# Two transformer layers with causal attention, ternary feed-forward and routed experts

A Trainium2 kernel in raw Bass, and a series of changes to it. Each change is traced through the code, then its result is given.

The kernel keeps the 2048-token activations in SBUF and runs blocks for weight preparation, layer norms, attention, routing and experts, with hand-placed semaphores ordering the engines inside each block. In `attention`, `heads` walks 4 batches and 16 heads on every compute engine. PE projects through `a_ps`, forms causal scores in `s_ps`, transposes probabilities through `t_ps` and accumulates outputs in `o_ps`. ACT and DVE evacuate most PSUM results as two fp16 parts, DVE finds the row maxima, ACT takes the exponentials and GpSimd normalises them. Per-head buffers such as `qT`, `p` and `pT` alternate between two copies, and waits computed from the batch and head numbers, some offset by starting increments, guard each reuse.

## The inputs

The reference program's inputs, by name, type and shape:

~~~text
L0_attn_hidden_states: float32 [4, 512, 256]
L0_attn_Wq: float32 [3072, 256]
L0_attn_Wkva: float32 [128, 256]
L0_attn_kv_a_norm_weight: float32 [64]
L0_attn_Wkvb: float32 [4096, 64]
L0_attn_Wo: float32 [256, 2048]
L0_attn_cos: float32 [1, 64]
L0_attn_sin: float32 [1, 64]
L0_ffn_weight: float32 [256, 256]
L0_ffn_rram_variation: float32 [256, 256]
L1_attn_W_K: float32 [16, 128, 256]
L1_attn_W_Q: float32 [16, 128, 256]
L1_attn_W_V: float32 [16, 128, 256]
L1_attn_W_O: float32 [256, 2048]
L1_ffn_gate_weight: float32 [128, 256]
L1_ffn_gate_up_proj: float32 [48, 192, 256]
L1_ffn_down_proj: float32 [48, 256, 96]
L1_ffn_old_to_new: int32 [128]
~~~

## The kernel

This version passes the check below. Parts that the changes do not touch are left out, as marked.

~~~python
from contextlib import ExitStack
import numpy as np
import concourse.bass as bass
from concourse import mybir
F32 = mybir.dt.float32
F16 = mybir.dt.float16
BF16 = mybir.dt.bfloat16
I32 = mybir.dt.int32
U32 = mybir.dt.uint32
ALU = mybir.AluOpType
ACT = mybir.ActivationFunctionType
X = mybir.AxisListType.X
P = 128
T, D = 2048, 256
NT = T // P
S, B = 512, 4
TPB = S // P
KD = D // P
H = 16
NOPE, ROPE, LORA, DV = 128, 64, 64, 128
E_OLD, E, INTER, CAP, TOPK = 128, 48, 96, 96, 8
SLOTS = E * CAP
W_SCALE = 1024.0
P_SCALE = 4096.0
O_SCALE = 16.0
FREE = 1
Q_AT = {3: 0, 2: 512, 0: 896, 1: 1024}
K_AT = {0: 0, 1: 512, 3: 896, 2: 1024}
CAUSAL = 1280
def dyn(start, size):
    return bass.ds(start, size)
class Chain:
    def __init__(self, eng, done, start, per):
        self.eng, self.done, self.start, self.per, self.n = eng, done, start, per, 0
    def link(self, ins, spare=None):
        self.n += 1
        ins.then_inc(self.done, 1)
        self.eng.wait_ge(self.done, self.start + self.n)
        if spare is not None:
            self.eng.memset(spare, 0.0)
    def end(self):
        assert self.n == self.per, self.n
def prepare(nc, d, G, sem, sb, ps):
# ... lines 44 to 48 left out
    ZR = 12
    with ExitStack() as c, nc.Block("prepare") as block:
# ... lines 51 to 62 left out
        def _(sp):
            sp.dma_start(w[:, :, :], d["ffn_wT"].rearrange("(k p) o -> p k o", p=P)).then_inc(loaded_w, 16)
            sp.dma_start(rram[:, :, :], d["rramT"].rearrange("(k p) o -> p k o", p=P)).then_inc(loaded_w, 16)
            sp.dma_start(gate[:, :], d["gate_w"]).then_inc(loaded_g, 16)
            sp.dma_start(o2n_i[:, :], d["o2n"]).then_inc(loaded_g, 16)
            sp.dma_start(G["x"][:, :].rearrange("p (t d) -> p t d", d=D), d["x"].rearrange("(t p) d -> p t d", p=P)).then_inc(loaded_x, 16)
            sp.wait_ge(zero_ready, 1)
            for table in ("scratch_a", "scratch_b"):
                rows = d[table].rearrange("(a p r) d -> a p (r d)", p=P, r=ZR)
                for i in range(SLOTS // (P * ZR)):
                    sp.dma_start(rows[i], zero[:, :]).then_inc(scratch, 16)
            sp.wait_ge(scratch, 16 * 2 * SLOTS // (P * ZR))
            sp.wait_ge(loaded_x, 16)
        @block.gpsimd
        def _(pool):
            for t, v in ((G["ident"], 0.0), (G["ident_h"], 0.0), (G["ident_b"], 0.0), (G["mask_b"], 0.0),
                         (G["tri_b"], 1.0), (G["ones_b"], 1.0), (ones, 1.0)):
                pool.memset(t[:, :], v).then_inc(zeroed, 1)
            pool.wait_ge(zeroed, 7)
            for t in (G["ident"], G["ident_h"], G["ident_b"]):
                pool.affine_select(out=t[:, :], in_=t[:, :], compare_op=ALU.not_equal, fill=1.0, base=0,
                                   pattern=[[-1, P]], channel_multiplier=1).then_inc(consts, 1)
            pool.affine_select(out=G["mask_b"][:, :], in_=G["mask_b"][:, :], compare_op=ALU.is_ge, fill=-1e30,
                               base=0, pattern=[[-1, P]], channel_multiplier=1).then_inc(consts, 1)
            pool.affine_select(out=G["tri_b"][:, :], in_=G["tri_b"][:, :], compare_op=ALU.is_ge, fill=0.0,
                               base=0, pattern=[[1, P]], channel_multiplier=-1).then_inc(consts, 1)
            pool.iota(cols[:, :], pattern=[[1, E]], base=0, channel_multiplier=0,
                      allow_small_or_imprecise_dtypes=True).then_inc(consts, 1)
        @block.scalar
        def _(act):
            act.wait_ge(gate_mm, 1)
            act.activation(G["gate"][:, :, 0, :], gp[:, 0:KD, :], ACT.Copy, scale=W_SCALE).then_inc(gate_hi, 1)
        @block.tensor
        def _(pe):
            pe.wait_ge(picked, 1)
            for k in range(KD):
                pe.matmul(gp[:, k, :], gate[:, k * P:(k + 1) * P], sel[:, :], start=True, stop=True)
            pe.matmul(gp[:, KD, :], ones[:, :], sel[:, :], start=True, stop=True).then_inc(gate_mm, 1)
        @block.vector
        def _(dve):
            ch = Chain(dve, chain, 0, 10)
            dve.memset(zero[:, :], 0.0).then_inc(zero_ready, 1)
            dve.wait_ge(loaded_g, 32)
            dve.wait_ge(consts, 6)
            ch.link(dve.tensor_copy(o2n[:, :], o2n_i[:, :]))
            dve.tensor_scalar(sel[:, :], cols[:, :], o2n[:, 0:1], None, ALU.is_equal).then_inc(picked, 1)
            dve.wait_ge(loaded_w, 32)
            ch.link(dve.tensor_scalar(sign[:, :, :], w[:, :, :], 0.2, None, ALU.is_gt))
            ch.link(dve.scalar_tensor_tensor(sign[:, :, :], w[:, :, :], -0.2, sign[:, :, :], ALU.is_lt, ALU.subtract))
            ch.link(dve.scalar_tensor_tensor(w[:, :, :], sign[:, :, :], -0.6, rram[:, :, :], ALU.mult, ALU.add))
            for part in range(3):
                ch.link(dve.tensor_copy(G["ffn_w"][:, :, part, :], w[:, :, :]))
                if part < 2:
                    ch.link(dve.tensor_tensor(w[:, :, :], w[:, :, :], G["ffn_w"][:, :, part, :], ALU.subtract))
            dve.wait_ge(gate_hi, 1)
            dve.scalar_tensor_tensor(G["gate"][:, :, 1, :], gp[:, 0:KD, :], W_SCALE, G["gate"][:, :, 0, :],
                                     ALU.mult, ALU.subtract)
            ch.link(dve.tensor_scalar(G["absent"][:, :], gp[:, KD, :], 0.5, -3e38, ALU.is_lt, ALU.mult))
            ch.end()
def absorb(nc, d, G, sem, sb, ps):
# ... lines 123 to 127 left out
    HPB = 4
    with ExitStack() as c, nc.Block("absorb") as block:
# ... lines 130 to 143 left out
        def _(sp):
            sp.dma_start(cs[:, 0:1], d["cos"].rearrange("a r -> r a")).then_inc(loaded["rope"], 16)
            sp.dma_start(cs[:, 1:2], d["sin"].rearrange("a r -> r a")).then_inc(loaded["rope"], 16)
            sp.dma_start(kpe[:, :], d["kpe_w"]).then_inc(loaded["rope"], 16)
            sp.dma_start(kva[:, :, :], d["kvaT"].rearrange("(k p) l -> p k l", p=P)).then_inc(loaded["kva"], 16)
            sp.dma_start(G["c_norm"][:, :], d["c_norm"]).then_inc(loaded["kva"], 16)
            kvb = d["kvb"].rearrange("(h r) l -> r h l", r=NOPE + DV)
            sp.dma_start(wq[:, :, :], d["wq"].rearrange("(h r) i -> r h i", r=NOPE + ROPE)[0:NOPE]).then_inc(loaded["wq"], 16)
            sp.dma_start(wk[:, :, :], kvb[0:NOPE]).then_inc(loaded["wk"], 16)
            sp.dma_start(wpe[:, :, :], d["wpeT"].rearrange("(k p) q -> p k q", p=P)).then_inc(loaded["wpe"], 16)
            sp.dma_start(wv[:, :, :], kvb[NOPE:NOPE + DV]).then_inc(loaded["wv"], 16)
            sp.dma_start(wo[:, :, :], d["woT"].rearrange("(h r) o -> r h o", r=DV)).then_inc(loaded["wo"], 16)
        @block.gpsimd
        def _(pool):
            pool.memset(swap[:, :], 0.0).then_inc(swap0, 1)
            pool.wait_ge(swap0, 1)
            half = ROPE // 2
            pool.affine_select(out=swap[:, :], in_=swap[:, :], compare_op=ALU.not_equal, fill=-1.0, base=half,
                               pattern=[[-1, ROPE]], channel_multiplier=1).then_inc(swap0, 1)
            pool.wait_ge(swap0, 2)
            pool.affine_select(out=swap[:, :], in_=swap[:, :], compare_op=ALU.not_equal, fill=1.0, base=-half,
                               pattern=[[-1, ROPE]], channel_multiplier=1).then_inc(swap1, 1)
        @block.tensor
        def _(pe):
# ... lines 168 to 185 left out
            for g in range(H // 4):
# ... lines 187 to 191 left out
                last.then_inc(filled, 1)
        def nope(g, part):
            return q_w[:, :, part, g * HPB * P:(g + 1) * HPB * P].rearrange("p k (h c) -> p k h c", h=HPB)[:, :, :, 0:LORA]
        def rope(k, part):
            return q_w[:, k, part, :].rearrange("p (h c) -> p h c", h=H)[:, :, LORA:P]
        def raw_rope(k):
            return wpe[:, k, :].rearrange("p (h c) -> p h c", h=H)
        @block.scalar
        def _(act):
            act.wait_ge(loaded["wpe"], 16)
            for k in range(KD):
                act.activation(rope(k, 0), raw_rope(k), ACT.Copy, scale=W_SCALE)
            act.wait_ge(loaded["kva"], 32)
            act.activation(kv_w[:, :, 0, 0:LORA], kva[:, :, :], ACT.Copy, scale=W_SCALE)
            act.wait_ge(pe_mm, 1)
            act.activation(kv_w[:, :, 0, LORA:P], rp[:, 1:3, :], ACT.Copy, scale=W_SCALE).then_inc(high, 1)
            for g in range(H // HPB):
                act.wait_ge(filled, g + 1)
                for k in range(KD):
                    last = act.activation(nope(g, 0)[:, k], bank[g][:, k * 256:(k + 1) * 256].rearrange("p (h c) -> p h c", h=HPB),
                                          ACT.Copy, scale=W_SCALE)
                last.then_inc(high, 1)
            for g in range(H // 4):
                act.wait_ge(filled, 4 + g + 1)
                act.activation(vo_w[:, 2 * g:2 * g + 2, 0, :], bank[g][:, :].rearrange("p (a o) -> p a o", a=2),
                               ACT.Copy, scale=W_SCALE).then_inc(high, 1)
        @block.vector
        def _(dve):
# ... lines 220 to 223 left out
            dve.scalar_tensor_tensor(rot[:, :], G["ident"][0:ROPE, 0:ROPE], cs[:, 0:1], rot[:, :],
                                     ALU.mult, ALU.add).then_inc(rot_made, 1)
            dve.wait_ge(rot_mm, 1)
            dve.tensor_copy(rr[:, :], rp[0:ROPE, 0, :]).then_inc(rot_sq, 1)
# ... lines 228 to 246 left out
def tiles(nc, d, G, sem, sb, ps, tag, ffn=False, latent=False, route=False):
    def s(name, used=True):
        return sem(f"{tag}_{name}") if used else None
    W = TPB * D
# ... lines 251 to 263 left out
    LN_CHAIN, FFN_CHAIN = 2, 2
    with ExitStack() as c, nc.Block(f"tiles_{tag}") as block:
# ... lines 266 to 284 left out
        if route:
# ... lines 286 to 301 left out
            CHAIN = 20
        def h_of(g):
            return h[:, dyn(g * W, W)] if route else h[:, :]
        @block.gpsimd
        def _(pool):
            pool.memset(minus_half[:, :], -0.5).then_inc(consts, 1)
            if route:
                pool.iota(first_slot[:, :, :], pattern=[[0, TPB], [CAP, E]], base=0, channel_multiplier=0,
                          allow_small_or_imprecise_dtypes=True).then_inc(consts, 1)
            pool.wait_ge(consts, 1 + int(route))
            with pool.Fori(0, norms * B) as n:
                pool.wait_ge(stat_ready, n + 1)
                pool.tensor_tensor(rstd[:, :], var[:, :], minus_half[:, :], ALU.pow).then_inc(rstd_ready, 1)
            if route:
                for t in range(NT):
                    if t % TPB == 0:
                        pool.wait_ge(idx_ready, FREE + t // TPB + 1)
                    for k in range(TOPK):
                        at = t * TOPK + k
                        pool.indirect_dma_start(
                            out=d["scratch_a"], out_offset=bass.IndirectOffsetOnAxis(ap=G["slot"][:, at:at + 1], axis=0),
                            in_=h[:, t * D:(t + 1) * D], in_offset=None, bounds_check=SLOTS - 1,
                            oob_is_err=False).then_inc(scattered, 16)
                pool.wait_ge(scattered, 16 * NT * TOPK)
        @block.scalar
        def _(act):
            act.sem_inc(h_turned, FREE)
            if ffn:
                with act.Fori(0, B) as g:
                    act.wait_ge(q_turned, g + 1)
                    act.activation(qT[:, :, :], q_ps[:, :, :], ACT.Copy).then_inc(qT_ready, 1)
            with act.Fori(0, B) as g:
                act.wait_ge(h_ready, g + 1)
                act.wait_ge(h_turned, FREE + g)
                act.activation(h_parts[:, 0, :], h_of(g), ACT.Copy).then_inc(h_hi, 1)
                act.wait_ge(h_turned, FREE + g + 1)
                act.activation(hT[:, 0, :, dyn(g * S, S)], turn_ps[:, 0, :, :], ACT.Copy).then_inc(hT_a, 1)
            if latent:
                with act.Fori(0, B) as g:
                    act.wait_ge(c_ready, FREE + g + 1)
                    act.activation(G["c"][:, dyn(g * TPB, TPB), 0, :], ckv[:, :, :], ACT.Copy).then_inc(c_hi, 1)
                    act.wait_ge(k_turned, g + 1)
                    act.activation(G["kT"][:, :, dyn(g * S, S)], k_ps[:, :, :], ACT.Copy).then_inc(kT_ready, 1)
            if route:
                with act.Fori(0, B) as g:
                    act.wait_ge(top_ready, g + 1)
                    for j in range(TPB):
                        last = act.activation(prob[:, j, :], logit[:, j, :], ACT.Exp, bias=ntop[:, j:j + 1])
                    last.then_inc(e_ready, 1)
# ... lines 351 to 421 left out
        def _(dve):
            def layernorm(g, turn, done):
                ch = Chain(dve, chain, turn * LN_CHAIN, LN_CHAIN)
                for j in range(TPB):
# ... lines 426 to 429 left out
                ch.link(last)
                dve.tensor_scalar(var[:, :], mv[:, :, 1], 1e-5, None, ALU.add).then_inc(stat_ready, 1)
                dve.wait_ge(rstd_ready, turn + 1)
                for j in range(TPB):
                    at = j * D
# ... lines 435 to 439 left out
            if ffn:
                ffn_chain = s("ffn_chain")
                with dve.Fori(0, B) as g:
                    layernorm(g, g, ffn_chain)
                    dve.wait_ge(ffn_chain, g * FFN_CHAIN + 1)
                    dve.tensor_scalar(above[:, :], h_of(g), 0.33, None, ALU.is_gt).then_inc(ffn_chain, 1)
                    dve.wait_ge(ffn_chain, g * FFN_CHAIN + 2)
                    dve.scalar_tensor_tensor(q[:, dyn(g * W, W)], h_of(g), -0.33, above[:, :],
                                             ALU.is_lt, ALU.subtract).then_inc(q_ready, 1)
                with dve.Fori(0, B) as g:
                    dve.wait_ge(y_ready, g + 1)
                    dve.scalar_tensor_tensor(x[:, dyn(g * W, W)], y_ps[:, :], -0.25, x[:, dyn(g * W, W)],
                                             ALU.mult, ALU.add).then_inc(x_added, 1)
                dve.wait_ge(x_added, FREE + B)
            with dve.Fori(0, B) as g:
                layernorm(g, g + B * int(ffn), h_ready)
                dve.wait_ge(h_hi, g + 1)
                dve.wait_ge(h_ready, g + 1)
                dve.tensor_tensor(h_parts[:, 1, :], h_of(g), h_parts[:, 0, :], ALU.subtract).then_inc(h_lo, 1)
                dve.wait_ge(h_turned, FREE + g + 1)
                dve.tensor_copy(hT[:, 1, :, dyn(g * S, S)], turn_ps[:, 1, :, :]).then_inc(hT_v, 1)
            if latent:
                latent_chain = s("latent_chain")
                dve.sem_inc(c_lo, FREE)
                with dve.Fori(0, B) as g:
# ... lines 465 to 470 left out
                    ch.end()
                    dve.tensor_scalar(var[:, :], var[:, :], 1 / LORA, 1e-6, ALU.mult, ALU.add).then_inc(stat_ready, 1)
                    dve.wait_ge(rstd_ready, g + 1 + B * (1 + int(ffn)))
                    for j in range(TPB):
                        last = dve.scalar_tensor_tensor(ckv[:, j, 0:LORA], ckv[:, j, 0:LORA], rstd[:, j:j + 1],
# ... lines 476 to 478 left out
                    dve.tensor_tensor(G["c"][:, dyn(g * TPB, TPB), 1, :], ckv[:, :, :],
                                      G["c"][:, dyn(g * TPB, TPB), 0, :], ALU.subtract).then_inc(c_lo, 1)
            if route:
                zeroed = s("sum_zeroed")
# ... lines 483 to 485 left out
                with dve.Fori(0, B) as g:
# ... lines 487 to 494 left out
                    ch.link(last)
                    dve.tensor_scalar(ntop[:, :], top[:, :, 0], -1.0, None, ALU.mult).then_inc(top_ready, 1)
                    ch.link(dve.tensor_scalar(edge[:, :], top[:, :, TOPK - 1], -1e38, None, ALU.max))
                    for j in range(TPB):
# ... lines 499 to 529 left out
                    dve.scalar_tensor_tensor(G["slot"][:, dyn(g * TPB * TOPK, TPB * TOPK)], flat, -1.0, late[:, :],
                                             ALU.add, ALU.add).then_inc(idx_ready, 1)
                    ch.end()
def experts(nc, d, G, sem, sb, ps, tag):
    def s(name):
        return sem(f"{tag}_{name}")
    EC = 4
    NCH = E // EC
    SW = 256
# ... lines 539 to 542 left out
    CHAIN = 3
    with ExitStack() as c, nc.Block(f"experts_{tag}") as block:
# ... lines 545 to 559 left out
        def _(sp):
            def load(n, par):
                for m in range(EC):
                    sp.dma_start(gu[par][:, m], gu_d[n, :, m]).then_inc(loaded[par], 16)
                sp.dma_start(dn[par][:, :, :], dn_d[n]).then_inc(loaded[par], 16)
                sp.dma_start(xs[par][:, :, :], xs_d[n]).then_inc(loaded[par], 16)
            load(0, 0)
            load(1, 1)
            for n in range(NCH):
                sp.wait_ge(y_ready, FREE + n + 1)
                sp.dma_start(ys_d[n], ys[n % 2][:, :, :]).then_inc(stored[n % 2], 16)
                if n + 2 < NCH:
                    load(n + 2, n % 2)
            for par in range(2):
                sp.wait_ge(stored[par], 16 + 16 * NCH // 2)
        LOADS = 16 * (EC + 2)
        @block.tensor
        def _(pe):
            def turn(it, n, par):
                pe.wait_ge(loaded[par], LOADS * (it + 1))
                pe.wait_ge(xT_ready, FREE + n)
                for m in range(EC):
                    for k in range(KD):
                        last = pe.transpose(t_ps[:, m, k * CAP:(k + 1) * CAP], xs[par][:, m, k * P:(k + 1) * P],
                                            G["ident"][0:CAP, 0:CAP])
                last.then_inc(turned, 1)
# ... lines 586 to 617 left out
        def _(act):
            with act.Fori(0, NCH) as n:
                act.wait_ge(turned, n + 1)
                act.activation(xT[:, :, :], t_ps[:, :, 0:KD * CAP], ACT.Copy).then_inc(xT_ready, 1)
                act.wait_ge(gu_mm, n + 1)
                act.activation(e[:, :, :], gu_ps[0:INTER, :, 0:CAP], ACT.Exp, scale=-1.0).then_inc(e_ready, 1)
        @block.vector
        def _(dve):
            for par in range(2):
                dve.sem_inc(stored[par], 16)
            with dve.Fori(0, NCH // 2) as it:
                for par in range(2):
                    n = it * 2 + par
                    ch = Chain(dve, chain, n * CHAIN, CHAIN)
                    dve.wait_ge(e_ready, n + 1)
                    ch.link(dve.tensor_scalar(e[:, :, :], e[:, :, :], 1.0, None, ALU.add))
                    ch.link(dve.reciprocal(e[:, :, :], e[:, :, :]))
                    ch.link(dve.tensor_tensor(e[:, :, :], gu_ps[0:INTER, :, 0:CAP], e[:, :, :], ALU.mult))
                    dve.tensor_tensor(hid[:, :, :], gu_ps[0:INTER, :, CAP:2 * CAP], e[:, :, :], ALU.mult).then_inc(h_ready, 1)
                    ch.end()
                    dve.wait_ge(y_mm, n + 1)
                    dve.wait_ge(stored[par], 16 * (it + 1))
                    dve.tensor_copy(ys[par][:, :, :], y_ps[0:CAP, :, :]).then_inc(y_ready, 1)
    NB = 4
    gathered = [s(f"gathered{i}") for i in range(NB)]
    cleared, combined, cchain = s("cleared"), s("combined"), s("combine_chain")
    with ExitStack() as c, nc.Block(f"combine_{tag}") as block:
        y = [sb(f"y{i}", [P, TOPK, D], F32, c) for i in range(NB)]
        @block.gpsimd
        def _(pool):
            pool.wait_ge(cleared, NB)
            for t in range(NT):
                if t >= NB:
                    pool.wait_ge(combined, t - NB + 1)
                for k in range(TOPK):
                    at = t * TOPK + k
                    pool.indirect_dma_start(
                        out=y[t % NB][:, k, :], out_offset=None, in_=d["scratch_b"],
                        in_offset=bass.IndirectOffsetOnAxis(ap=G["slot"][:, at:at + 1], axis=0),
                        bounds_check=SLOTS - 1, oob_is_err=False).then_inc(gathered[t % NB], 16)
        @block.vector
        def _(dve):
            for i in range(NB):
                dve.memset(y[i][:, :, :], 0.0).then_inc(cleared, 1)
            with dve.Fori(0, NT // NB) as it:
                for i in range(NB):
                    dve.wait_ge(gathered[i], 16 * TOPK * (it + 1))
                    at = (it * NB + i) * D
                    for k in range(TOPK):
                        xt = G["x"][:, dyn(at, D)]
                        ins = dve.scalar_tensor_tensor(xt, y[i][:, k, :], G["slot_w"][:, dyn((it * NB + i) * TOPK + k, 1)],
                                                       xt, ALU.mult, ALU.add)
                        if k < TOPK - 1:
                            ins.then_inc(cchain, 1)
                            dve.wait_ge(cchain, (it * NB + i) * (TOPK - 1) + k + 1)
                    ins.then_inc(combined, 1)
def load_l1(nc, d, G, sem, sb, ps, c):
# ... lines 675 to 679 left out
    with ExitStack() as c1, nc.Block("load_l1") as block:
# ... lines 681 to 687 left out
        def _(sp):
            for i in range(4):
                if i >= 2:
                    sp.wait_ge(low, i - 1)
                sp.dma_start(view[i], src[i]).then_inc(raw_in[i], 16)
        @block.scalar
        def _(act):
            for i in range(4):
                act.wait_ge(raw_in[i], 16)
                act.activation(parts[i][:, :, 0, :], view[i], ACT.Copy, scale=W_SCALE).then_inc(high, 1)
        @block.vector
        def _(dve):
            for i in range(4):
                dve.wait_ge(high, i + 1)
                dve.scalar_tensor_tensor(parts[i][:, :, 1, :], view[i], W_SCALE, parts[i][:, :, 0, :],
                                         ALU.mult, ALU.subtract).then_inc(low, 1)
def attention(nc, d, G, sem, sb, ps, tag, latent):
    def s(name):
        return sem(f"{tag}_{name}")
    NPROJ = 1 if latent else 3
    NO = H // 2 if latent else H
    scale = (NOPE + ROPE if latent else DV) ** -0.5
    proj_mm, proj_hi, proj_done = s("proj_mm"), s("proj_hi"), s("proj_done")
    s_mm, max_ready, exp_done, rinv_ready, p_ready = s("scores_mm"), s("max_ready"), s("exp_done"), s("rinv_ready"), s("p_ready")
    turned, t_hi, t_done = s("p_turned"), s("pT_hi"), s("pT_done")
    o_mm, o_hi, o_done, y_mm, y_done = s("o_mm"), s("o_hi"), s("o_done"), s("y_mm"), s("y_done")
    v_ready = s("v_ready") if latent else None
    hT = G["hT"]
    order = (3, 2, 0, 1)
    PIECES = 4
    HALVES = 2
    QUERY, KEYS, VALUES = range(3)
    def proj_count(b, h, which):
        if latent:
            return b * H + h
        if which == VALUES:
            return b * 3 * H + (2 * H + h if isinstance(h, int) and h >= H - 2 else h * 3 + 6)
        return b * 3 * H + ((2 * h if isinstance(h, int) and h < 2 else h * 3 - 2) + which)
    with ExitStack() as c, nc.Block(f"attention_{tag}") as block:
        qT = [sb(f"qT{i}", [P, 2, S], F16, c) for i in range(2)]
        if latent:
            v = [sb("v_batch", [P, TPB, 2, LORA], F16, c)] * 2
        else:
            kTh = [sb(f"kTh{i}", [P, 2, S], F16, c) for i in range(2)]
            v = [sb(f"v{i}", [P, TPB, 2, P], F16, c) for i in range(2)]
        p = [sb(f"p{i}", [P, CAUSAL], F32, c) for i in range(2)]
        pT = [sb(f"pT{i}", [P, 2, CAUSAL], F16, c) for i in range(2)]
        nmax = [sb(f"nmax{i}", [P, TPB], F32, c) for i in range(2)]
        scaled = sb("scaled", [P, 2], F32, c)
        total = [sb(f"total{i}", [P, TPB], F32, c) for i in range(2)]
        rinv = [sb(f"rinv{i}", [P, TPB], F32, c) for i in range(2)]
        oT = sb("oT", [P, NO, 2, S], F16, c)
        s_ps = ps("s_ps", [P, 1536], F32, c)
        t_ps = ps("pt_ps", [P, 1536], F32, c)
        o_ps = ps("o_ps", [P, S], F32, c)
        a_ps = ps("a_ps", [P, S], F32, c)
        def heads(eng, step, finish, start):
            with eng.Fori(0, B) as b:
                start(b)
                step(b, 0, 0)
                step(b, 1, 1)
                with eng.Fori(2, H - 2, 2) as h:
                    step(b, h, 0)
                    step(b, h + 1, 1)
                step(b, H - 2, 0)
                step(b, H - 1, 1)
                finish(b)
        def inner(h):
            return not isinstance(h, int)
        @block.tensor
        def _(pe):
            def project(b, h, par, which):
                pe.wait_ge(proj_done, FREE + proj_count(b, h, which))
                tok = dyn(b * S, S)
                if which != VALUES:
                    w = G["q_w"] if latent else (G["w_q"], G["w_k"])[which]
                    for k in range(KD):
                        for a, x in ((0, 0), (0, 1), (1, 0)):
                            last = pe.matmul(a_ps[:, :], w[:, k, a, dyn(h * P, P)], hT[:, k, x, tok],
                                             start=k + a + x == 0, stop=k * a == 1)
                else:
                    for j in range(TPB):
                        for k in range(KD):
                            for a, x in ((0, 0), (0, 1), (1, 0)):
                                last = pe.matmul(a_ps[:, j * P:(j + 1) * P], hT[:, k, a, dyn(b * S + j * P, P)],
                                                 G["w_v"][:, k, x, dyn(h * P, P)], start=k + a + x == 0, stop=k * a == 1)
                last.then_inc(proj_mm, 1)
            def scores(b, h, par):
                n = b * H + h
                pe.wait_ge(proj_done, FREE + proj_count(b, h, QUERY if latent else KEYS) + 1)
                if not inner(h) and h == 0:
                    pe.wait_ge(y_done, FREE + b)
                for i, upto in zip(order, (1, 3, 3, 4)):
                    pe.wait_ge(exp_done, n * PIECES + upto)
                    cols = (i + 1) * P
                    here = s_ps[:, Q_AT[i]:Q_AT[i] + cols]
                    for e, (a, x) in enumerate(((0, 0), (0, 1), (1, 0))):
                        keys = G["kT"][:, x, dyn(b * S, cols)] if latent else kTh[par][:, x, 0:cols]
                        last = pe.matmul(here, qT[par][:, a, i * P:(i + 1) * P], keys, start=e == 0, stop=e == 2)
                        if e == 0:
                            pe.matmul(s_ps[:, Q_AT[i] + i * P:Q_AT[i] + cols], G["ident_b"][:, :], G["mask_b"][:, :],
                                      start=False, stop=False)
                    last.then_inc(s_mm, 1)
            def turn(b, h, par):
                n = b * H + h
                pe.wait_ge(p_ready, n * PIECES + PIECES)
                for half, tiles in enumerate(((0,), (1, 3, 2))):
                    pe.wait_ge(t_done, n * HALVES + half + 1)
                    for j in tiles:
                        for i in range(j, TPB):
                            at = K_AT[j] + (i - j) * P
                            last = pe.transpose(t_ps[:, at:at + P], p[par][:, Q_AT[i] + j * P:Q_AT[i] + (j + 1) * P],
                                                G["ident"][:, :])
                    last.then_inc(turned, 1)
            def outputs(b, h, pars):
                pe.wait_ge(t_done, (b * H + h) * HALVES + 2 * HALVES)
                if not latent:
                    pe.wait_ge(proj_done, FREE + proj_count(b, h, VALUES) + 1)
                pe.wait_ge(o_done, FREE + b * NO + ((h >> 1) if latent else h))
                rows = P // len(pars)
                for j in range(TPB):
                    for e, (a, x) in enumerate(((0, 0), (0, 1), (1, 0))):
                        for side, par in enumerate(pars):
                            last = pe.matmul(o_ps[side * rows:(side + 1) * rows, j * P:S], v[par][:, j, a, :],
                                             pT[par][:, x, K_AT[j]:K_AT[j] + (TPB - j) * P],
                                             start=j + e == 0, stop=j == TPB - 1 and e == 2)
                last.then_inc(o_mm, 1)
            def step(b, h, par):
                if not inner(h) and h == 0:
                    for which in range(1 if latent else 2):
                        project(b, h, par, which)
                scores(b, h, par)
                if inner(h) or h < H - 1:
                    project(b, h + 1, 1 - par, QUERY)
                if latent and par == 1 and (inner(h) or h >= 3):
                    outputs(b, h - 2, (0, 1))
                if inner(h) or h >= 1:
                    turn(b, h - 1, 1 - par)
                if latent:
                    return
                if inner(h) or h < H - 1:
                    project(b, h + 1, 1 - par, KEYS)
                if inner(h) or h >= 2:
                    outputs(b, h - 2, (par,))
                if inner(h) or h >= 1:
                    project(b, h - 1, 1 - par, VALUES)
            def finish(b):
                turn(b, H - 1, 1)
                if not latent:
                    project(b, H - 1, 1, VALUES)
                    outputs(b, H - 2, (0,))
                outputs(b, H - 1, (0, 1) if latent else (1,))
                pe.wait_ge(o_done, FREE + (b + 1) * NO)
                w = G["vo_w"] if latent else G["w_o"]
                for i in range(TPB):
                    for m in range(NO):
                        for a, x in ((0, 0), (0, 1), (1, 0)):
                            last = pe.matmul(s_ps[:, i * D:(i + 1) * D], oT[:, m, a, i * P:(i + 1) * P], w[:, m, x, :],
                                             start=m + a + x == 0, stop=m == NO - 1 and a == 1)
                last.then_inc(y_mm, 1)
            def start(b):
                if latent:
                    pe.wait_ge(v_ready, b + 1)
            for free in (proj_done, o_done, y_done):
                pe.sem_inc(free, FREE)
            pe.sem_inc(exp_done, PIECES)
            pe.sem_inc(t_done, HALVES)
            heads(pe, step, finish, start)
        def proj_out(par, which):
            if which == QUERY:
                return (lambda part: qT[par][:, part, :]), a_ps[:, :]
            if which == KEYS:
                return (lambda part: kTh[par][:, part, :]), a_ps[:, :]
            return (lambda part: v[par][:, :, part, :]), a_ps[:, :].rearrange("p (j d) -> p j d", j=TPB)
        def proj_scale(which):
            return (scale if which == QUERY else 1.0) / W_SCALE
        def o_part(at, part):
            return oT[:, at, part, :] if isinstance(at, int) else oT[:, dyn(at, 1), part, :].rearrange("p a c -> p (a c)")
        def step_of(project, scored, turn, inverse, outputs):
            def step(b, h, par):
                if not inner(h) and h == 0:
                    for which in range(1 if latent else 2):
                        project(b, h, par, which)
                scored(b, h, par)
                if inner(h) or h < H - 1:
                    project(b, h + 1, 1 - par, QUERY)
                if latent and par == 1 and (inner(h) or h >= 3):
                    outputs(b, h - 2)
                inverse(b, h, par)
                if inner(h) or h >= 1:
                    turn(b, h - 1, 1 - par)
                if latent:
                    return
                if inner(h) or h < H - 1:
                    project(b, h + 1, 1 - par, KEYS)
                if inner(h) or h >= 2:
                    outputs(b, h - 2)
                if inner(h) or h >= 1:
                    project(b, h - 1, 1 - par, VALUES)
            def finish(b):
                turn(b, H - 1, 1)
                if not latent:
                    project(b, H - 1, 1, VALUES)
                    outputs(b, H - 2)
                outputs(b, H - 1)
            return step, finish
        @block.scalar
        def _(act):
            def project(b, h, par, which):
                act.wait_ge(proj_mm, proj_count(b, h, which) + 1)
                to, src = proj_out(par, which)
                act.activation(to(0), src, ACT.Copy, scale=proj_scale(which)).then_inc(proj_hi, 1)
            def exps(b, h, par):
                for i, upto in zip(order, (1, 3, 3, 4)):
                    act.wait_ge(max_ready, (b * H + h) * PIECES + upto)
                    cols = (i + 1) * P
                    act.activation(p[par][:, Q_AT[i]:Q_AT[i] + cols], s_ps[:, Q_AT[i]:Q_AT[i] + cols], ACT.Exp,
                                   bias=nmax[par][:, i:i + 1], accum_out=total[par][:, i:i + 1]).then_inc(exp_done, 1)
            def turn(b, h, par):
                n = b * H + h
                for half, (lo, hi) in enumerate(((0, 512), (512, CAUSAL))):
                    act.wait_ge(turned, n * HALVES + half + 1)
                    act.activation(pT[par][:, 0, lo:hi], t_ps[:, lo:hi], ACT.Copy).then_inc(t_hi, 1)
            def outputs(b, h):
                at = (h >> 1) if latent else h
                act.wait_ge(o_mm, b * NO + at + 1)
                act.activation(o_part(at, 0), o_ps[:, :], ACT.Copy, scale=O_SCALE / P_SCALE).then_inc(o_hi, 1)
            def start(b):
                if latent:
                    act.wait_ge(y_mm, FREE + b)
                    act.activation(v[0][:, :, :, :], G["c"][:, dyn(b * TPB, TPB), :, 0:LORA], ACT.Copy).then_inc(v_ready, 1)
            act.sem_inc(y_mm, FREE)
            heads(act, *step_of(project, exps, turn, lambda b, h, par: None, outputs), start)
        @block.vector
        def _(dve):
            def project(b, h, par, which):
                dve.wait_ge(proj_hi, proj_count(b, h, which) + 1)
                to, src = proj_out(par, which)
                dve.scalar_tensor_tensor(to(1), src, proj_scale(which), to(0), ALU.mult, ALU.subtract).then_inc(proj_done, 1)
            def maxima(b, h, par):
                n = b * H + h
                for i, upto in zip(order, (1, 3, 3, 4)):
                    dve.wait_ge(s_mm, n * PIECES + upto)
                    dve.tensor_reduce(nmax[par][:, i:i + 1], s_ps[:, Q_AT[i]:Q_AT[i] + (i + 1) * P], X, ALU.max,
                                      negate=True).then_inc(max_ready, 1)
            def inverse(b, h, par):
                dve.wait_ge(exp_done, (b * H + h) * PIECES + 2 * PIECES)
                dve.reciprocal(rinv[par][:, :], total[par][:, :]).then_inc(rinv_ready, 1)
            def turn(b, h, par):
                n = b * H + h
                for half, (lo, hi) in enumerate(((0, 512), (512, CAUSAL))):
                    dve.wait_ge(t_hi, n * HALVES + half + 1)
                    dve.tensor_tensor(pT[par][:, 1, lo:hi], t_ps[:, lo:hi], pT[par][:, 0, lo:hi],
                                      ALU.subtract).then_inc(t_done, 1)
            def outputs(b, h):
                at = (h >> 1) if latent else h
                dve.wait_ge(o_hi, b * NO + at + 1)
                dve.scalar_tensor_tensor(o_part(at, 1), o_ps[:, :], O_SCALE / P_SCALE, o_part(at, 0), ALU.mult,
                                         ALU.subtract).then_inc(o_done, 1)
            step, last_outputs = step_of(project, maxima, turn, inverse, outputs)
            def finish(b):
                last_outputs(b)
                dve.wait_ge(y_mm, FREE + b + 1)
                dve.scalar_tensor_tensor(G["x"][:, dyn(b * TPB * D, TPB * D)], s_ps[:, 0:TPB * D], 1 / (W_SCALE * O_SCALE),
                                         G["x"][:, dyn(b * TPB * D, TPB * D)], ALU.mult, ALU.add).then_inc(y_done, 1)
            heads(dve, step, finish, lambda b: None)
        @block.gpsimd
        def _(pool):
            def step(b, h, par):
                pool.wait_ge(rinv_ready, b * H + h + 1)
                pool.tensor_tensor(scaled[:, par:par + 1], rinv[par][:, 0:1], rinv[par][:, 0:1], ALU.add)
                for i in order:
                    part = p[par][:, Q_AT[i]:Q_AT[i] + (i + 1) * P]
                    pool.tensor_scalar(part, part, rinv[par][:, i:i + 1], P_SCALE, ALU.mult, ALU.mult).then_inc(p_ready, 1)
            heads(pool, step, lambda b: None, lambda b: None)
def build(nc, d, out, until=99):
    ctx = ExitStack()
    with ctx:
        held = []
        def sem(name):
            held.append(nc.alloc_semaphore(name=name))
            return held[-1]
        def renew_semaphores():
            nc.clear_and_free_semaphores(held)
            held.clear()
            nc.all_engine_barrier()
        taken = set(d)
        def fresh(name):
            while name in taken:
                name += "_"
            taken.add(name)
            return name
        def sb(name, shape, dt=F32, c=ctx):
            return c.enter_context(nc.sbuf_tensor(fresh(name), shape, dt))
        def ps(name, shape, dt=F32, c=ctx):
            return c.enter_context(nc.psum_tensor(fresh(name), shape, dt))
        G = {"spare": sb("spare", [P, 1])}
# ... lines 985 to 1012 left out
        for rnd in range(2):
            if until > 4 + 2 * rnd:
                experts(nc, d, G, sem, sb, ps, f"m{rnd}")
            if rnd == 0 and until > 5:
                renew_semaphores()
                with ExitStack() as c1:
# ... lines 1019 to 1025 left out
            def _(sp):
                sp.dma_start(out.rearrange("(t p) d -> p t d", p=P), G["x"][:, :].rearrange("p (t d) -> p t d", d=D)).then_inc(stored, 16)
                sp.wait_ge(stored, 16)
kernel_until = 99
def kernel(**inputs):
# ... lines 1031 to 1034 left out
    wq = a["L0_attn_Wq"]
    heads = wq.reshape(H, NOPE + ROPE, D)
    def turned(name):
        w = a[name]
        return w.reshape(-1, w.shape[-1]).T
    arrays = {
        "x": a["L0_attn_hidden_states"].reshape(T, D),
        "wq": wq,
        "wpeT": heads[:, NOPE:].transpose(2, 0, 1).reshape(D, H * ROPE),
        "kvaT": a["L0_attn_Wkva"][:LORA].T,
        "kpe_w": a["L0_attn_Wkva"][LORA:],
# ... lines 1046 to 1063 left out
    d = {k: nc.dram_tensor(k, v.shape, mybir.dt.from_np(v.dtype), kind="ExternalInput").ap() for k, v in arrays.items()}
    for name in ("scratch_a", "scratch_b"):
        d[name] = nc.dram_tensor(name, (SLOTS, D), F32).ap()
    out = nc.dram_tensor("out", (T, D), F32, kind="ExternalOutput").ap()
# ... lines 1068 to 1071 left out
~~~

## The check

Each version is built for the chip and then run in the instruction-level simulator with its race detector on. The run must end, and the outputs must be finite and agree with the reference within bounds. A version can fail by a data race (a PSUM bank conflict among them), a semaphore race, a deadlock, NaN or inf, wrong values, a read of memory that it has not written, or a refusal by the build. The simulator fills memory that was never written with NaN and refuses most reads of bytes that still belong to an earlier tile.

## Change 1, to the kernel above

~~~diff
--- before.py
+++ after.py
@@ -721,8 +721,10 @@
         if latent:
             return b * H + h
         if which == VALUES:
-            return b * 3 * H + (2 * H + h if isinstance(h, int) and h >= H - 2 else h * 3 + 6)
-        return b * 3 * H + ((2 * h if isinstance(h, int) and h < 2 else h * 3 - 2) + which)
+            return b * 3 * H + (2 * H + h if isinstance(h, int) and h >= H - 2 else h * 3 + 5)
+        if which == KEYS:
+            return b * 3 * H + (1 + h if isinstance(h, int) and h < 2 else h * 3 - 2)
+        return b * 3 * H + h * 3
     with ExitStack() as c, nc.Block(f"attention_{tag}") as block:
         qT = [sb(f"qT{i}", [P, 2, S], F16, c) for i in range(2)]
         if latent:
@@ -746,14 +748,22 @@
                 start(b)
                 step(b, 0, 0)
                 step(b, 1, 1)
-                with eng.Fori(2, H - 2, 2) as h:
+                with eng.Fori(2, H - 4, 2) as h:
                     step(b, h, 0)
                     step(b, h + 1, 1)
-                step(b, H - 2, 0)
-                step(b, H - 1, 1)
+                for h in range(H - 4, H):
+                    step(b, h, h % 2)
                 finish(b)
         def inner(h):
             return not isinstance(h, int)
+        def first(b, h, par, project):
+            if not inner(h) and h == 0:
+                project(b, 0, 0, QUERY)
+                if latent:
+                    project(b, 1, 1, QUERY)
+                else:
+                    project(b, 0, 0, KEYS)
+                    project(b, 1, 1, KEYS)
         @block.tensor
         def _(pe):
             def project(b, h, par, which):
@@ -774,7 +784,8 @@
                 last.then_inc(proj_mm, 1)
             def scores(b, h, par):
                 n = b * H + h
-                pe.wait_ge(proj_done, FREE + proj_count(b, h, QUERY if latent else KEYS) + 1)
+                last_made = KEYS if not latent and not inner(h) and h == 0 else QUERY
+                pe.wait_ge(proj_done, FREE + proj_count(b, h, last_made) + 1)
                 if not inner(h) and h == 0:
                     pe.wait_ge(y_done, FREE + b)
                 for i, upto in zip(order, (1, 3, 3, 4)):
@@ -813,24 +824,25 @@
                                              start=j + e == 0, stop=j == TPB - 1 and e == 2)
                 last.then_inc(o_mm, 1)
             def step(b, h, par):
-                if not inner(h) and h == 0:
-                    for which in range(1 if latent else 2):
-                        project(b, h, par, which)
+                first(b, h, par, project)
                 scores(b, h, par)
-                if inner(h) or h < H - 1:
-                    project(b, h + 1, 1 - par, QUERY)
-                if latent and par == 1 and (inner(h) or h >= 3):
-                    outputs(b, h - 2, (0, 1))
+                if latent:
+                    if inner(h) or h < H - 2:
+                        project(b, h + 2, par, QUERY)
+                elif inner(h) or h >= 1:
+                    project(b, h - 1, 1 - par, VALUES)
                 if inner(h) or h >= 1:
                     turn(b, h - 1, 1 - par)
                 if latent:
+                    if par == 1 and (inner(h) or h >= 3):
+                        outputs(b, h - 2, (0, 1))
                     return
                 if inner(h) or h < H - 1:
-                    project(b, h + 1, 1 - par, KEYS)
+                    project(b, h + 1, 1 - par, QUERY)
                 if inner(h) or h >= 2:
                     outputs(b, h - 2, (par,))
-                if inner(h) or h >= 1:
-                    project(b, h - 1, 1 - par, VALUES)
+                if inner(h) or h < H - 2:
+                    project(b, h + 2, par, KEYS)
             def finish(b):
                 turn(b, H - 1, 1)
                 if not latent:
@@ -865,25 +877,26 @@
             return oT[:, at, part, :] if isinstance(at, int) else oT[:, dyn(at, 1), part, :].rearrange("p a c -> p (a c)")
         def step_of(project, scored, turn, inverse, outputs):
             def step(b, h, par):
-                if not inner(h) and h == 0:
-                    for which in range(1 if latent else 2):
-                        project(b, h, par, which)
+                first(b, h, par, project)
                 scored(b, h, par)
-                if inner(h) or h < H - 1:
-                    project(b, h + 1, 1 - par, QUERY)
-                if latent and par == 1 and (inner(h) or h >= 3):
-                    outputs(b, h - 2)
+                if latent:
+                    if inner(h) or h < H - 2:
+                        project(b, h + 2, par, QUERY)
+                elif inner(h) or h >= 1:
+                    project(b, h - 1, 1 - par, VALUES)
                 inverse(b, h, par)
                 if inner(h) or h >= 1:
                     turn(b, h - 1, 1 - par)
                 if latent:
+                    if par == 1 and (inner(h) or h >= 3):
+                        outputs(b, h - 2)
                     return
                 if inner(h) or h < H - 1:
-                    project(b, h + 1, 1 - par, KEYS)
+                    project(b, h + 1, 1 - par, QUERY)
                 if inner(h) or h >= 2:
                     outputs(b, h - 2)
-                if inner(h) or h >= 1:
-                    project(b, h - 1, 1 - par, VALUES)
+                if inner(h) or h < H - 2:
+                    project(b, h + 2, par, KEYS)
             def finish(b):
                 turn(b, H - 1, 1)
                 if not latent:
~~~

The change reorders the attention projections, issuing latent queries and non-latent keys earlier, renumbers `proj_count` to match, peels two more heads from the loop, and moves the latent `outputs` call after `turn`. Two things are to be checked: whether every `proj_count` value matches the order in which all engines run `project`, and whether each `pT` buffer still holds the heads that the latent `outputs` reads when its matmuls run.

The latent arm of `first` projects queries 0 and 1, and step h projects h + 2 while `h < H - 2`, so the order is 0 to 15, as `b * H + h` says. In the other arm the order is Q0, K0, K1, Q1, K2, then V(h-1), Q(h+1), K(h+2) per step, which puts Q at 3h, later K at 3h - 2 and V up to V13 at 3h + 5, with V14 and V15 at 46 and 47. PE, ACT and DVE all follow it, so the counts hold.

In latent step 3, PE runs `turn(b, 2, 0)` and then `outputs(b, 1, (0, 1))`, which needs heads 0 and 1 in `pT[0]` and `pT[1]`. ACT's `turn` for head 2 waits for `turned` >= 5, raised by the last of four first-half transposes, and then writes `pT[0][:, 0, 0:512]`.

PE still has six second-half transposes to run before the `j` = 0 matmuls that read those columns. Their `t_done` >= 6 wait shows only that heads 0 and 1 arrived. No wait orders ACT's write against those reads, so head 2 races with head 0 in `pT[0]`.

Verdict: it fails with a data race.

Result: the version failed with a data race.

~~~text
RaceCondition: Single-core race (core 0)
WRITE(pT0) without proper synchronization with prior op READ(pT0) which is PE instruction #509, but this WRITE is only synchronized with PE instructions through #498.
Prior Instruction I-1377 :  PE Matmult out=[dt.float32@o_ps_set:[[512, 64], [1, 512]]] in=[dt.float16@pT0_set:[[2560, 128], [1, 512]], dt.float16@v_batch_set+64:[[512, 128], [1, 64]]] start_tensor_calc=False stop_tensor_calc=False tile_size=(128, 64) tile_position=(0, 0) 
Current Instruction I-1995 : ACT Activation wait:S[l0_p_turned]>=R[Activation_tmp_1992] out=[dt.float16@pT0_set:[[2560, 128], [1, 512]]] in=[dt.float32@pt_ps_set:[[1536, 128], [1, 512]], 0, 1, 0] func=ActivationFunctionType.Copy  update:S[l0_pT_hi]++1
~~~

## Change 2, to the kernel above

~~~diff
--- before.py
+++ after.py
@@ -721,8 +721,10 @@
         if latent:
             return b * H + h
         if which == VALUES:
-            return b * 3 * H + (2 * H + h if isinstance(h, int) and h >= H - 2 else h * 3 + 6)
-        return b * 3 * H + ((2 * h if isinstance(h, int) and h < 2 else h * 3 - 2) + which)
+            return b * 3 * H + (2 * H + h if isinstance(h, int) and h >= H - 2 else h * 3 + 5)
+        if which == KEYS:
+            return b * 3 * H + (1 + h if isinstance(h, int) and h < 2 else h * 3 - 2)
+        return b * 3 * H + h * 3
     with ExitStack() as c, nc.Block(f"attention_{tag}") as block:
         qT = [sb(f"qT{i}", [P, 2, S], F16, c) for i in range(2)]
         if latent:
@@ -746,14 +748,22 @@
                 start(b)
                 step(b, 0, 0)
                 step(b, 1, 1)
-                with eng.Fori(2, H - 2, 2) as h:
+                with eng.Fori(2, H - 4, 2) as h:
                     step(b, h, 0)
                     step(b, h + 1, 1)
-                step(b, H - 2, 0)
-                step(b, H - 1, 1)
+                for h in range(H - 4, H):
+                    step(b, h, h % 2)
                 finish(b)
         def inner(h):
             return not isinstance(h, int)
+        def first(b, h, par, project):
+            if not inner(h) and h == 0:
+                project(b, 0, 0, QUERY)
+                if latent:
+                    project(b, 1, 1, QUERY)
+                else:
+                    project(b, 0, 0, KEYS)
+                    project(b, 1, 1, KEYS)
         @block.tensor
         def _(pe):
             def project(b, h, par, which):
@@ -774,7 +784,8 @@
                 last.then_inc(proj_mm, 1)
             def scores(b, h, par):
                 n = b * H + h
-                pe.wait_ge(proj_done, FREE + proj_count(b, h, QUERY if latent else KEYS) + 1)
+                last_made = KEYS if not latent and not inner(h) and h == 0 else QUERY
+                pe.wait_ge(proj_done, FREE + proj_count(b, h, last_made) + 1)
                 if not inner(h) and h == 0:
                     pe.wait_ge(y_done, FREE + b)
                 for i, upto in zip(order, (1, 3, 3, 4)):
@@ -813,24 +824,25 @@
                                              start=j + e == 0, stop=j == TPB - 1 and e == 2)
                 last.then_inc(o_mm, 1)
             def step(b, h, par):
-                if not inner(h) and h == 0:
-                    for which in range(1 if latent else 2):
-                        project(b, h, par, which)
+                first(b, h, par, project)
                 scores(b, h, par)
-                if inner(h) or h < H - 1:
-                    project(b, h + 1, 1 - par, QUERY)
-                if latent and par == 1 and (inner(h) or h >= 3):
-                    outputs(b, h - 2, (0, 1))
+                if latent:
+                    if inner(h) or h < H - 2:
+                        project(b, h + 2, par, QUERY)
+                    if par == 1 and (inner(h) or h >= 3):
+                        outputs(b, h - 2, (0, 1))
+                elif inner(h) or h >= 1:
+                    project(b, h - 1, 1 - par, VALUES)
                 if inner(h) or h >= 1:
                     turn(b, h - 1, 1 - par)
                 if latent:
                     return
                 if inner(h) or h < H - 1:
-                    project(b, h + 1, 1 - par, KEYS)
+                    project(b, h + 1, 1 - par, QUERY)
                 if inner(h) or h >= 2:
                     outputs(b, h - 2, (par,))
-                if inner(h) or h >= 1:
-                    project(b, h - 1, 1 - par, VALUES)
+                if inner(h) or h < H - 2:
+                    project(b, h + 2, par, KEYS)
             def finish(b):
                 turn(b, H - 1, 1)
                 if not latent:
@@ -865,25 +877,26 @@
             return oT[:, at, part, :] if isinstance(at, int) else oT[:, dyn(at, 1), part, :].rearrange("p a c -> p (a c)")
         def step_of(project, scored, turn, inverse, outputs):
             def step(b, h, par):
-                if not inner(h) and h == 0:
-                    for which in range(1 if latent else 2):
-                        project(b, h, par, which)
+                first(b, h, par, project)
                 scored(b, h, par)
-                if inner(h) or h < H - 1:
-                    project(b, h + 1, 1 - par, QUERY)
-                if latent and par == 1 and (inner(h) or h >= 3):
-                    outputs(b, h - 2)
+                if latent:
+                    if inner(h) or h < H - 2:
+                        project(b, h + 2, par, QUERY)
+                    if par == 1 and (inner(h) or h >= 3):
+                        outputs(b, h - 2)
+                elif inner(h) or h >= 1:
+                    project(b, h - 1, 1 - par, VALUES)
                 inverse(b, h, par)
                 if inner(h) or h >= 1:
                     turn(b, h - 1, 1 - par)
                 if latent:
                     return
                 if inner(h) or h < H - 1:
-                    project(b, h + 1, 1 - par, KEYS)
+                    project(b, h + 1, 1 - par, QUERY)
                 if inner(h) or h >= 2:
                     outputs(b, h - 2)
-                if inner(h) or h >= 1:
-                    project(b, h - 1, 1 - par, VALUES)
+                if inner(h) or h < H - 2:
+                    project(b, h + 2, par, KEYS)
             def finish(b):
                 turn(b, H - 1, 1)
                 if not latent:
~~~

The change issues latent queries and non-latent keys earlier and non-latent queries and values at new points, renumbers `proj_count`, peels two more heads from the loop, and keeps the latent `outputs` before `turn`. Two things are to be checked: whether `proj_count` gives each projection its true place in the sequence on all engines, and whether `qT`, `kTh` and `v` are rewritten only after the matmuls reading their old contents.

On PE, ACT and DVE alike, the non-latent `first` makes Q0, K0, K1 as 0, 1, 2, and step 0 adds Q1, K2 as 3, 4. Each later step adds V(h-1), Q(h+1), K(h+2), so Q is at 3h, K from head 2 at 3h - 2 and V at 3h + 5. Keys end in step 13 and queries in step 14: V13 is 44, Q15 is 45, and V14 and V15 are 46 and 47, which `2 * H + h` returns. Latent queries run 0 to 15. `scores` waits for its own query, and its key, numbered lower, precedes it; for head 0 it waits for K0.

ACT writes a new part 0 after `proj_mm`, raised by the projection's last matmul, and DVE follows through `proj_hi`. The Trainium skill's TensorE page says matmuls complete in program order, so earlier readers have finished. K(h+2) and latent Q(h+2) follow `scores` of head h; non-latent Q(h+1) follows `scores` of h - 1. V(h-1) in step h follows `outputs` of h - 3 in step h - 1. Every rewrite trails its last reader.

Verdict: it passes the check.

Result: the version passed the check.

## Change 3, on top of change 2

~~~diff
--- before.py
+++ after.py
@@ -735,7 +735,7 @@
         p = [sb(f"p{i}", [P, CAUSAL], F32, c) for i in range(2)]
         pT = [sb(f"pT{i}", [P, 2, CAUSAL], F16, c) for i in range(2)]
         nmax = [sb(f"nmax{i}", [P, TPB], F32, c) for i in range(2)]
-        scaled = sb("scaled", [P, 2], F32, c)
+        minus_one = sb("minus_one", [P, 1], F32, c)
         total = [sb(f"total{i}", [P, TPB], F32, c) for i in range(2)]
         rinv = [sb(f"rinv{i}", [P, TPB], F32, c) for i in range(2)]
         oT = sb("oT", [P, NO, 2, S], F16, c)
@@ -875,7 +875,7 @@
             return (scale if which == QUERY else 1.0) / W_SCALE
         def o_part(at, part):
             return oT[:, at, part, :] if isinstance(at, int) else oT[:, dyn(at, 1), part, :].rearrange("p a c -> p (a c)")
-        def step_of(project, scored, turn, inverse, outputs):
+        def step_of(project, scored, turn, outputs):
             def step(b, h, par):
                 first(b, h, par, project)
                 scored(b, h, par)
@@ -886,7 +886,6 @@
                         outputs(b, h - 2)
                 elif inner(h) or h >= 1:
                     project(b, h - 1, 1 - par, VALUES)
-                inverse(b, h, par)
                 if inner(h) or h >= 1:
                     turn(b, h - 1, 1 - par)
                 if latent:
@@ -920,7 +919,7 @@
                 n = b * H + h
                 for half, (lo, hi) in enumerate(((0, 512), (512, CAUSAL))):
                     act.wait_ge(turned, n * HALVES + half + 1)
-                    act.activation(pT[par][:, 0, lo:hi], t_ps[:, lo:hi], ACT.Copy).then_inc(t_hi, 1)
+                    act.activation(pT[par][:, 0, lo:hi], t_ps[:, lo:hi], ACT.Copy, scale=P_SCALE).then_inc(t_hi, 1)
             def outputs(b, h):
                 at = (h >> 1) if latent else h
                 act.wait_ge(o_mm, b * NO + at + 1)
@@ -930,7 +929,7 @@
                     act.wait_ge(y_mm, FREE + b)
                     act.activation(v[0][:, :, :, :], G["c"][:, dyn(b * TPB, TPB), :, 0:LORA], ACT.Copy).then_inc(v_ready, 1)
             act.sem_inc(y_mm, FREE)
-            heads(act, *step_of(project, exps, turn, lambda b, h, par: None, outputs), start)
+            heads(act, *step_of(project, exps, turn, outputs), start)
         @block.vector
         def _(dve):
             def project(b, h, par, which):
@@ -943,21 +942,18 @@
                     dve.wait_ge(s_mm, n * PIECES + upto)
                     dve.tensor_reduce(nmax[par][:, i:i + 1], s_ps[:, Q_AT[i]:Q_AT[i] + (i + 1) * P], X, ALU.max,
                                       negate=True).then_inc(max_ready, 1)
-            def inverse(b, h, par):
-                dve.wait_ge(exp_done, (b * H + h) * PIECES + 2 * PIECES)
-                dve.reciprocal(rinv[par][:, :], total[par][:, :]).then_inc(rinv_ready, 1)
             def turn(b, h, par):
                 n = b * H + h
                 for half, (lo, hi) in enumerate(((0, 512), (512, CAUSAL))):
                     dve.wait_ge(t_hi, n * HALVES + half + 1)
-                    dve.tensor_tensor(pT[par][:, 1, lo:hi], t_ps[:, lo:hi], pT[par][:, 0, lo:hi],
-                                      ALU.subtract).then_inc(t_done, 1)
+                    dve.scalar_tensor_tensor(pT[par][:, 1, lo:hi], t_ps[:, lo:hi], P_SCALE, pT[par][:, 0, lo:hi],
+                                             ALU.mult, ALU.subtract).then_inc(t_done, 1)
             def outputs(b, h):
                 at = (h >> 1) if latent else h
                 dve.wait_ge(o_hi, b * NO + at + 1)
                 dve.scalar_tensor_tensor(o_part(at, 1), o_ps[:, :], O_SCALE / P_SCALE, o_part(at, 0), ALU.mult,
                                          ALU.subtract).then_inc(o_done, 1)
-            step, last_outputs = step_of(project, maxima, turn, inverse, outputs)
+            step, last_outputs = step_of(project, maxima, turn, outputs)
             def finish(b):
                 last_outputs(b)
                 dve.wait_ge(y_mm, FREE + b + 1)
@@ -967,11 +963,17 @@
         @block.gpsimd
         def _(pool):
             def step(b, h, par):
-                pool.wait_ge(rinv_ready, b * H + h + 1)
-                pool.tensor_tensor(scaled[:, par:par + 1], rinv[par][:, 0:1], rinv[par][:, 0:1], ALU.add)
-                for i in order:
+                n = b * H + h
+                for at, i in enumerate(order):
+                    pool.wait_ge(exp_done, n * PIECES + PIECES + at + 1)
+                    pool.tensor_tensor(rinv[par][:, i:i + 1], total[par][:, i:i + 1], minus_one[:, :],
+                                       ALU.pow).then_inc(rinv_ready, 1)
                     part = p[par][:, Q_AT[i]:Q_AT[i] + (i + 1) * P]
-                    pool.tensor_scalar(part, part, rinv[par][:, i:i + 1], P_SCALE, ALU.mult, ALU.mult).then_inc(p_ready, 1)
+                    pool.wait_ge(rinv_ready, n * PIECES + at + 2)
+                    pool.tensor_tensor(part, part, rinv[par][:, i:i + 1].to_broadcast([P, (i + 1) * P]),
+                                       ALU.mult).then_inc(p_ready, 1)
+            pool.memset(minus_one[:, :], -1.0).then_inc(rinv_ready, 1)
+            pool.wait_ge(rinv_ready, 1)
             heads(pool, step, lambda b: None, lambda b: None)
 def build(nc, d, out, until=99):
     ctx = ExitStack()
~~~

The change moves the softmax reciprocal from the Vector engine to GpSimd as a per-piece `pow` with `minus_one`, and applies `P_SCALE` when `t_ps` is copied into `pT`. Two things are to be checked: whether the `exp_done` and `rinv_ready` thresholds count the starting increments and each piece exactly, and whether `total[par]` and `p[par]` are rewritten by a later head only after GpSimd has finished with them.

`pe.sem_inc(exp_done, PIECES)` starts `exp_done` at 4, and ACT adds one per piece in the sequence of `order`. Piece `at` of head n is complete at 4n + 4 + at + 1, exactly GpSimd's wait. The memset of `minus_one` takes `rinv_ready` to 1, and each `pow` adds one, so that piece's `pow` brings it to 4n + at + 2, the threshold before the multiply. Four multiplies per head raise `p_ready`, matching PE's `n * PIECES + PIECES`.

ACT's exponentials for head h rewrite `total[par]` and `p[par]` after `max_ready`, which DVE raises after `s_mm` from PE's `scores` of head h. PE issues those after `turn` of head h - 2, which waited for all four `p_ready` increments of that head. Each multiply follows its `pow`, so GpSimd has finished with both buffers, and PE's transposes of `p[par]` precede the new scores in matmul order.

ACT and DVE both apply `P_SCALE` to `t_ps`, so the two parts sum to 4096 times the probability, within fp16 range, and `O_SCALE / P_SCALE` still removes the factor.

Verdict: it passes the check.

Result: the version passed the check.
